# A change to a kernel

A Trainium2 kernel in raw Bass. Each change is traced through the code before it is run; then its result is given, and at the end why.

## The inputs

The reference program's inputs, by name, type and shape:

~~~text
x: float32 [2, 2048, 512]
cond_1024: float32 [2, 512]
L0_cond_Wm: float32 [512, 3072]
L0_cond_bm: float32 [3072]
L0_cond_Lam_re: float32 [128]
L0_cond_Lam_im: float32 [128]
L0_cond_B_re: float32 [128, 512]
L0_cond_B_im: float32 [128, 512]
L0_cond_C_re: float32 [512, 128]
L0_cond_C_im: float32 [512, 128]
L0_cond_D_diag: float32 [512]
L0_cond_log_step: float32 [128]
L0_cond_Wc: float32 [512, 1024]
L0_cond_bc: float32 [1024]
L0_cond_W1: float32 [512, 2048]
L0_cond_b1: float32 [2048]
L0_cond_W2: float32 [2048, 512]
L0_cond_b2: float32 [512]
L1_cond_ln_g: float32 [512]
L1_cond_ln_b: float32 [512]
L1_cond_Wg: float32 [512, 512]
L1_cond_bg: float32 [512]
L1_cond_Wb: float32 [512, 512]
L1_cond_bb: float32 [512]
L1_cond_Wqkv: float32 [1536, 512]
L1_cond_bqkv: float32 [1536]
L1_cond_Wp: float32 [512, 512]
L1_cond_bp: float32 [512]
L1_cond_W1: float32 [2048, 512]
L1_cond_b1: float32 [2048]
L1_cond_W2: float32 [512, 2048]
L1_cond_b2: float32 [512]
~~~

## The kernel

This version passes the check below. Parts that the changes do not touch are left out, as marked.

~~~python
import concourse.bass as bass
from concourse import mybir
from contextlib import ExitStack
B, L, D = 2, 2048, 512
OPERAND_STEP = 128
P = 128
KT = D // P
FF = 2048
FT = FF // P
HEADS, HD = 16, 32
HG = P // HD
NG = HEADS // HG
CH = 512
NCH = L // CH
# ... lines 15 to 60 left out
def prep_stage(nc, sb, sem, psum, a, ident, columns, s5, x, wgb, lent, vec_dram):
# ... lines 62 to 77 left out
    ld_ssm, ld_cond, ld_row, ld_wc, ld_wgb = (sem(f"prep_ld_{n}") for n in ("ssm", "cond", "row", "wc", "wgb"))
# ... lines 79 to 94 left out
    with nc.Block() as block:
        @block.sync
        def _(sp):
            sp.dma_start(cond[:, :], a["cond_1024"]).then_inc(ld_cond, 16)
            for n, name in enumerate(("Lam_re", "Lam_im", "log_step")):
                sp.dma_start(lam[:, n:n + 1], a["L0_cond_" + name].rearrange("(p o) -> p o", o=1)).then_inc(ld_ssm, 16)
            for n, name in enumerate(("B_re", "B_im")):
                sp.dma_start(b_in[:, n, :], a["L0_cond_" + name]).then_inc(ld_ssm, 16)
            for n, name in enumerate(("C_re", "C_im")):
# ... lines 104 to 107 left out
            for b in range(B):
                for at, n, name in ((0, 6, "L0_cond_bm"), (6, 2, "L0_cond_bc"), (8, 1, "L1_cond_bg"), (9, 1, "L1_cond_bb")):
                    sp.dma_start(mod[b:b + 1, at:at + n, :], rows(a[name], n)).then_inc(ld_row, 16)
                for at, name in enumerate(("L1_cond_ln_g", "L1_cond_ln_b")):
                    sp.dma_start(ln_gb[b:b + 1, at:at + 1, :], rows(a[name], 1)).then_inc(ld_row, 16)
            sp.dma_start(wc[:, :, :], a["L0_cond_Wc"].rearrange("(k p) n -> p k n", p=P)).then_inc(ld_wc, 16)
            for n, name in enumerate(("Wg", "Wb")):
# ... lines 115 to 132 left out
        def _(pe):
# ... lines 134 to 145 left out
            for group, first in enumerate(range(0, 10, SIDE)):
                if group == 0:
                    pe.wait_ge(ld_wm[0], 32)
                    pe.wait_ge(ld_wm[1], 32)
                if group == 1:
# ... lines 151 to 157 left out
                if group == 2:
# ... lines 159 to 182 left out
        def _(act):
# ... lines 184 to 189 left out
            for n, times in enumerate((2.0, -2.0)):
# ... lines 191 to 315 left out
def s5_stage(nc, sb, sem, psum, a, ident, columns, s5, x, ahead, w1_stage, y_first, vec_dram, y_dram):
# ... lines 317 to 345 left out
    def sync(sp):
# ... lines 347 to 361 left out
        for piece, tile in enumerate(w1_stage[:2]):
# ... lines 363 to 468 left out
    def vector(dve):
# ... lines 470 to 527 left out
        for c in range(STEPS):
# ... lines 529 to 539 left out
            for n, (v, table) in enumerate(((re, cos), (im, sin), (im, cos), (re, sin))):
                dve.tensor_tensor(prod[:, n, :], v, table[:, :], ALU.mult).then_inc(prod_ready, 1)
            dve.wait_ge(prod_ready, 4 * (c + 1))
            for n, out in enumerate((re, im)):
# ... lines 544 to 548 left out
            for n, (v, table) in enumerate(((re, cos), (im, sin), (im, cos), (re, sin))):
# ... lines 550 to 555 left out
    def gpsimd(pool):
        def turn(c):
            for n, op in enumerate((ALU.add, ALU.subtract)):
# ... lines 559 to 562 left out
        def turn_back(c):
            for n, op in enumerate((ALU.subtract, ALU.add)):
# ... lines 565 to 595 left out
def ffn_stage(nc, sb, sem, psum, a, ident, columns, state_space, ahead, w1_middle, later, stage, y_first, vec_dram, y_dram, z_dram):
# ... lines 597 to 639 left out
    def held(w, p):
        return next((n, pieces.index((w, p))) for n, pieces in enumerate(HELD) if (w, p) in pieces)
# ... lines 642 to 650 left out
        tile, before = held(w, p)
        if before:
            engine.wait_ge(w_ld[tile], 16 * before)
    def wait_split(engine, w, p):
        if (w, p) in LO_DVE:
            engine.wait_ge(wlo_dve, LO_DVE.index((w, p)) * FP + 1)
        else:
            engine.wait_ge(wlo_pool, FP * (POOL.index((w, p)) + 1))
# ... lines 659 to 930 left out
    def gpsimd(pool):
# ... lines 932 to 942 left out
        for n, (w, p) in enumerate(POOL):
# ... lines 944 to 978 left out
def load_max_rows(sp, queries, neg_rows, signal):
    row = queries[3 * HD:3 * HD + 1, :, :].bitcast(F32).rearrange("o h (t r i) -> o (h t) r i", r=4, i=32)
    for r in range(4):
        sp.dma_start(row[:, :, r, :], neg_rows[32 * r:32 * r + HG * TT, :].bitcast(F32)).then_inc(signal, 16)
def qkv_stage(nc, sb, sem, psum, a, ident, columns, feed, ahead, w1_middle, later, wq, rows_0, first, z_dram, sum_dram, q_dram, k_dram, v_dram):
    NC = B * NCH
# ... lines 985 to 1037 left out
    def sync(sp):
        sp.dma_start(bp_all[:, :], a["L1_cond_bp"].rearrange("(o d) -> o d", o=1).broadcast_to((P, D))).then_inc(bp_ld, 16)
        def load_rows(tile, dram, row, part, at, signal):
            src = dram.rearrange("e (g h d) t -> e g d h t", h=HG, d=HD)[part, 0, :, :, at:at + tile.shape[2]]
            sp.dma_start(tile[row * HD:(row + 1) * HD, :, :].bitcast(F32), src).then_inc(signal, 16)
        def step(c, n, nxt, search):
            begins, ends = (isinstance(c, int) and c == at for at in (NCH, NC - 1))
# ... lines 1045 to 1048 left out
            if ends:
                sp.wait_ge(v_ready, TT * (NC - 1))
                for row, part in enumerate((0, 0, 1)):
                    load_rows(first["queries1"], q_dram, row, part, CH, second_ld)
            for m in range(NM):
# ... lines 1054 to 1061 left out
                for part, tile in enumerate((o_hi[m % NO], o_lo[m % NO])):
# ... lines 1063 to 1067 left out
            for t in range(TT):
                if ends and t == 1:
# ... lines 1070 to 1157 left out
    def vector(dve):
# ... lines 1159 to 1180 left out
        def step(c, n, nxt, search):
            todo = [] if search is None else list(range(sum(map(sum, LOOKS[:search])), sum(map(sum, LOOKS[:search + 1]))))
            def find(number):
                for _ in range(number):
                    j = todo.pop(0)
                    kc, qt, h = product(j)
                    at = h * TT + qt
                    dve.wait_ge(max_ready, j + 1)
                    dve.tensor_reduce(first["part_max"][:, at, kc:kc + 1], psum[:, MX[j % 3], :], AX.X, ALU.max).then_inc(max_read, 1)
            for m in range(NM):
                if nxt is not None and m == 2:
                    moments(c + 1, nxt)
                if nxt is not None and m == 3:
                    gather_moments(c + 1)
                if nxt is not None and m == 5:
                    inverse(c + 1)
                if nxt is not None and m == 6:
                    normalise(c + 1, nxt)
                find(0 if search is None else LOOKS[search][m])
                dve.wait_ge(ohi_ready, NM * c + m + 1)
                dve.scalar_tensor_tensor(out=o_lo[m % NO][:, :], in0=psum[:, QK + m % 3, :], scalar=b_col[:, m:m + 1],
                                         in1=o_hi[m % NO][:, :].bitcast(F32), op0=ALU.add, op1=ALU.subtract).then_inc(olo_ready, 1)
            if nxt is None:
                dve.wait_ge(clear, 1)
                dve.wait_ge(max_read, HG * TT * NCH)
                negate_maxima(dve, first, turning, 0, row_ready)
            if nxt is not None:
                split(c + 1, nxt, (0, 1))
            for t in range(TT):
                take_values(c, t)
                if t == 0 and nxt is not None:
                    split(c + 1, nxt, (2, 3))
        dve.sem_inc(norm_ready, 1)
        dve.sem_inc(stat, MOMENT_STEPS)
        dve.sem_inc(ln_chain, INVERSE_STEPS)
        dve.sem_inc(uhi_ready, KT)
        dve.sem_inc(z_ld[0], 16)
        for stored in v_st:
            dve.sem_inc(stored, 16)
        dve.memset(first["maxima"][:, :], 0.0).then_inc(clear, 1)
        dve.wait_ge(consts, 10)
        dve.wait_ge(bv_ready, 1)
        steps(dve, step)
    def gpsimd(pool):
        def set_ones():
            feed["rows_read"](pool)
            pool.wait_ge(biased, 1)
            pool.wait_ge(ulo_ready, KT * (NCH + 1) + U_FREE)
            pool.memset(first["keys"][3 * HD:P, :, :].bitcast(F32), 1.0).then_inc(row_ones, 1)
            for tile in (first["queries"], first["queries1"]):
                pool.memset(tile[3 * HD:P, :, :].bitcast(F32), 0.0).then_inc(row_ones, 1)
            pool.wait_ge(row_ones, 3)
        def add_bias(c, n, rows):
            pool.wait_ge(norm_ready, c + 1)
            for t in range(TT):
                added = pool.tensor_tensor(z[n][:, t, :], rows[:, t, :], bp_all[:, :], ALU.add)
            added.then_inc(biased, 1)
        def split(c, n):
            for k in range(KT):
                pool.wait_ge(uhi_ready, KT * c + k + 1)
                pool.tensor_tensor(u_lo[n][:, k, :], u[k % 2][:, :], u_hi[n][:, k, :].bitcast(F32), ALU.subtract).then_inc(ulo_ready, 1)
        def step(c, n, nxt, search):
            if isinstance(c, int) and c == NCH:
                set_ones()
            if nxt is not None:
                add_bias(c + 1, nxt, z[nxt])
                split(c + 1, nxt)
        pool.wait_ge(bp_ld, 16)
        pool.wait_ge(wt_tp, 3 * KT)
        add_bias(0, 0, rows_0)
        steps(pool, step)
    return {"sync": sync, "tensor": tensor, "scalar": scalar, "vector": vector, "gpsimd": gpsimd}
def attention_stage(nc, sb, sem, psum, a, ident, spare, wp, later, first, q_dram, k_dram, v_dram, att_dram):
    R = 3 * HD
    NKT = L // P
    NKC = L // CH
    BLOCKS = NG * B * NCH
    PAIRS = NKT // 2
    NPROB, NPAIR, NQ = 6, 5, 3
    MAXES = HG * TT * NKC
    UNITS = HG * NKT
    AV_LAG, SUM_LAG = 3, 8
# ... lines 1263 to 1268 stand in the diff
    FIRST_TURN = 14
    sb("att_pad", [P, OPERAND_STEP - HD])
    keys = [first["keys"]] + [sb(f"keys{b}", [P, HG, L], F32R) for b in range(1, B)]
    queries = [first["queries"], first["queries1"]] + [sb(f"queries{n}", [P, HG, CH], F32R) for n in range(2, NQ)]
    values = [sb(f"values{b}", [P, NKT, P]) for b in range(B)]
    probs = [sb(f"probs{n}", [P, HG, CH]) for n in range(NPROB)]
    pair = [sb(f"pair{n}", [P, HG, CH]) for n in range(NPAIR - 1)] + [spare]
    ones = sb("att_ones", [P, HD])
    part_max, maxima = first["part_max"], first["maxima"]
    rows = sb("att_rows", [HG * TT, P], F32R)
    (o_sum, att), den = first["outs"], sb("den", [P, CH])
    v_st, v_stores = first["v_st"], 16 * ((TT // 2) * B * NCH + 1)
    summed = sb("summed", [P, CH])
    inv = sb("den_inverse", [P, CH // HD])
    att_hi, att_lo = sb("att_hi", [P, CH], F32R), sb("att_lo", [P, CH], F32R)
    k_ld = [[sem(f"k_ld{b}{half}") for half in range(2)] for b in range(B)]
    v_ld = [sem(f"v_ld{b}") for b in range(B)]
    q_ld, row_ld = [sem(f"q_ld{n}") for n in range(NQ)], sem("row_ld")
    att_st, consts = sem("att_st"), sem("att_consts")
    ones_ld, wp_ld, rows_zero = sem("ones_ld"), sem("wp_ld"), sem("queries_rows_zero")
    sc_ready, exp_ready = sem("scores_ready"), sem("exp_ready")
    av_ready, pair_ready, folded, sums_ready = sem("av_ready"), sem("pair_ready"), [sem(f"pairs_folded{n}") for n in range(2)], sem("sums_ready")
    max_ready, max_read, max_final, neg_ready = (sem(n) for n in ("max_ready", "max_read", "max_final", "neg_ready"))
    o_copied, den_turned, att_ready = (sem(n) for n in ("o_copied", "den_turned", "att_ready"))
    inverted, spread = sem("den_inverted"), sem("inverse_spread")
    weighed, att_split, half_made = sem("att_weighed"), sem("att_split"), sem("half_made")
    SC, MX, OUT = 0, 3, 7
    NMX = 4
    def place(count):
        w = count % (B * NCH)
        return w // 2 % B, w // (2 * B) * 2 + w % 2
    def group(count):
        return count // (B * NCH)
    def query_loads(count):
        return 64 * (count // NQ + (1 if count % NQ else 0))
    def searched(tile):
        return min((RATE + 1) * tile, RATE * tile + AHEAD, MAXES * (BLOCKS - 1))
    def fold_wait(engine, n):
        engine.wait_ge(folded[n % 2], 16 * (n // 2 + 1))
    SUMMED_AT = {2 * group[-1] + 1 + SUM_LAG: g for g, group in enumerate(GROUPS[:DIRECT])}
    WP_AT = (BLOCKS - 1) * NKT + 3
    WP_SLOTS = [(MAXES + 1) * (BLOCKS - 1) + k + sum(1 for tile in SUMMED_AT if tile <= WP_AT + k) for k in range(KT)]
    wt_tp, whi_ready, wlo_ready = (sem(f"p_{n}") for n in ("wt_tp", "whi", "wlo"))
    def turn_of(tile):
        if tile == FIRST_TURN:
            return 1
        if tile % NKT == TURN_KT and 1 < tile // NKT + 1 < BLOCKS:
            return tile // NKT + 1
        return None
    def sync(sp):
        def load_keys(g, b, half, n):
            src = k_dram.rearrange("e (g h d) t -> e g d h t", h=HG, d=HD)
            at, n_tok = half * (L // 2), L // 2
            sp.dma_start(keys[b][n * HD:(n + 1) * HD, :, at:at + n_tok].bitcast(F32),
                         src[n % 2, g, :, :, b * L + at:b * L + at + n_tok]).then_inc(k_ld[b][half], 16)
        def load_values(g, b):
            sp.dma_start(values[b][:, :, :],
                         v_dram[b * L:(b + 1) * L, g * P:(g + 1) * P].rearrange("(n p) c -> p n c", p=P)).then_inc(v_ld[b], 16)
        def load_queries(count, row):
            src = q_dram.rearrange("e (g h d) t -> e g d h t", h=HG, d=HD)
            b, chunk = place(count)
            at = b * L + chunk * CH
            sp.dma_start(queries[count % NQ][row * HD:(row + 1) * HD, :, :].bitcast(F32),
                         src[row // 2, group(count), :, :, at:at + CH]).then_inc(q_ld[count % NQ], 16)
        def clear_row(count):
            zero, row = (queries[count % NQ][n:n + 1, :, :].bitcast(F32) for n in (R + 1, R))
            sp.dma_start(row, zero).then_inc(q_ld[count % NQ], 16)
        def load_max_row(count):
            sp.wait_ge(neg_ready, count)
            row = queries[count % NQ][R:R + 1, :, :].bitcast(F32).rearrange("o h (t i) -> o (h t) i", i=P)
            sp.dma_start(row, rows[:, :].bitcast(F32)).then_inc(row_ld, 16)
        def store(count):
            b, chunk = place(count)
            g = group(count)
            sp.wait_ge(att_ready, count + 2)
            for part, tile in enumerate((att_hi, att_lo)):
                sp.dma_start(att_dram[part, g * P:(g + 1) * P, b * L + chunk * CH:b * L + (chunk + 1) * CH],
                             tile[:, :].bitcast(F32)).then_inc(att_st, 16)
        sp.sem_inc(att_st, 32)
        for half in range(2):
            sp.sem_inc(k_ld[0][half], 48)
        sp.sem_inc(q_ld[1], 64)
        for stored in v_st:
            sp.wait_ge(stored, 16 * ((TT // 2) * NCH + 1))
        load_values(0, 0)
        for b in range(1, B):
            sp.dma_start(keys[b][R:P, :, :].bitcast(F32), keys[0][R:P, :, :].bitcast(F32)).then_inc(ones_ld, 16)
        sp.wait_ge(rows_zero, 1)
        for row in range(3):
            load_queries(2, row)
        clear_row(2)
        for half in range(2):
            for n in range(3):
                load_keys(0, 1, half, n)
        for stored in v_st:
            sp.wait_ge(stored, v_stores)
        load_values(0, 1)
        def ends(count):
            return count >= 0 and place(count)[1] == NCH - 1 and group(count) < NG - 1
        def scored(count, tiles):
            sp.wait_ge(sc_ready, UNITS * count + HG * tiles)
        for count in range(BLOCKS):
            b, g = place(count)[0], group(count)
            renewed = count + NQ - 1
            for row in range(3):
                scored(count, 1 + 3 * row)
                if count > 0 and renewed < BLOCKS:
# ... lines 1376 to 1400 stand in the diff
                    sp.dma_start(wp[:, :, :], a["L1_cond_Wp"].rearrange("(m p) k -> p m k", p=P)).then_inc(wp_ld, 16)
                else:
                    sp.wait_ge(wt_tp, KT)
                sp.wait_ge(att_st, 32 * (BLOCKS - B * NCH + B * ahead + 2))
                later["load_result"](sp, 0, ahead)
                if ahead == 0:
                    sp.wait_ge(av_ready, NKT * count)
                    later["load_rows"](sp, 0, 0)
        scored(BLOCKS - 1, NKT)
        store(BLOCKS - 2)
        later["load_rows"](sp, 0, 1)
        later["load_vectors"](sp)
        store(BLOCKS - 1)
    def tensor(pe):
        items = [0]
        def ring_slot():
            number = items[0]
            items[0] += 1
            if number >= NMX:
                pe.wait_ge(max_read, number - NMX + 1)
            return psum[:, MX + number % NMX, :]
        def search(s):
            count, j = s // MAXES + 1, s % MAXES
            kc, qt, h = j // (HG * TT), j // HG % TT, j % HG
            b, _ = place(count)
            if j == 0:
                pe.wait_ge(q_ld[count % NQ], query_loads(count))
            if j in (0, MAXES // 2):
                pe.wait_ge(k_ld[b][2 * j // MAXES], 48 * (group(count) + 1))
            nc.tensor.matmul(ring_slot(), queries[count % NQ][:, h, qt * P:(qt + 1) * P],
                             keys[b][:, h, kc * CH:(kc + 1) * CH], start=True, stop=True).then_inc(max_ready, 1)
        def turn(count):
            pe.wait_ge(max_final, count)
            nc.tensor.transpose(ring_slot()[0:HG * TT, 0:P], maxima[:, 0:HG * TT], ident[:, :]).then_inc(max_ready, 1)
        def score(count, kt, h):
            if kt == 0 and h == 0 and count > 0:
                pe.wait_ge(row_ld, 16 * count)
            unit = UNITS * count + HG * kt + h
            if unit >= 3:
                pe.wait_ge(exp_ready, unit - 2)
            nc.tensor.matmul(psum[:, SC + unit % 3, :], keys[place(count)[0]][:, h, kt * P:(kt + 1) * P],
                             queries[count % NQ][:, h, :], start=True, stop=True).then_inc(sc_ready, 1)
        def weigh(tile):
            count, kt = tile // NKT, tile % NKT
            b, _ = place(count)
            pe.wait_ge(exp_ready, HG * (tile + 1))
            if kt == 0:
                pe.wait_ge(o_copied, count + 1)
                pe.wait_ge(v_ld[b], 16 * (group(count) + 1))
            for h in range(HG):
                mm = nc.tensor.matmul(psum[h * HD:(h + 1) * HD, OUT, :], values[b][:, kt, h * HD:(h + 1) * HD],
                                      probs[tile % NPROB][:, h, :], start=(kt == 0), stop=(kt == NKT - 1))
            mm.then_inc(av_ready, 1)
        def turn_weight(k):
            pe.wait_ge(wp_ld, 16)
            slot = ring_slot()
            for m in range(KT):
                mm = pe.transpose(slot[:, m * P:(m + 1) * P], wp[:, m, k * P:(k + 1) * P], ident[:, :])
            mm.then_inc(wt_tp, 1)
        def total(g):
            first_pair, last_pair = GROUPS[g][0], GROUPS[g][-1]
            if g < DIRECT:
                fold_wait(pe, FOLDS[last_pair])
                addends = [pair[last_pair % NPAIR]]
            elif g == DIRECT:
                pe.wait_ge(pair_ready, last_pair + 1)
                addends = [pair[first_pair % NPAIR], pair[last_pair % NPAIR]]
            else:
                pe.wait_ge(pair_ready, first_pair + 1)
                pe.wait_ge(exp_ready, UNITS * BLOCKS)
                addends = [pair[first_pair % NPAIR], probs[2 * last_pair % NPROB], probs[(2 * last_pair + 1) % NPROB]]
            slot = ring_slot()
            for n, addend in enumerate(addends):
                for h in range(HG):
                    mm = nc.tensor.matmul(slot[h * HD:(h + 1) * HD, :], ones[:, :], addend[:, h, :],
                                          start=(n == 0), stop=(n == len(addends) - 1))
            mm.then_inc(sums_ready, 1)
        for tile in range(BLOCKS * NKT):
            count, kt = tile // NKT, tile % NKT
            found = range(searched(tile), searched(tile + 1))
# ... lines 1481 to 1485 left out
            for h in range(HG):
                score(count, kt, h)
# ... lines 1488 to 1499 left out
        weigh(BLOCKS * NKT - 2)
        total(DIRECT)
        weigh(BLOCKS * NKT - 1)
        total(DIRECT + 1)
    def scalar(act):
# ... lines 1505 to 1516 left out
        for tile in range(BLOCKS * NKT):
            count, kt = tile // NKT, tile % NKT
            if tile >= NPROB:
                act.wait_ge(av_ready, tile - NPROB + 1)
                act.wait_ge(pair_ready, (tile - NPROB) // 2 + 1)
            for h in range(HG):
                unit = HG * tile + h
                act.wait_ge(sc_ready, unit + 1)
                act.activation(probs[tile % NPROB][:, h, :], psum[:, SC + unit % 3, :], ACT.Exp).then_inc(exp_ready, 1)
                if count > 0 and kt == 1 and h == 1:
                    copy_out(count - 1)
                if count > 1 and kt == 3 and h == 1:
                    split_high(count - 2)
            if WP_AT <= tile < WP_AT + KT:
                k = tile - WP_AT
                act.wait_ge(wt_tp, k + 1)
                act.activation(later["wt_hi"][:, k, :], psum[:, MX + WP_SLOTS[k] % NMX, :], ACT.Copy).then_inc(whi_ready, 1)
        split_high(BLOCKS - 2)
        copy_out(BLOCKS - 1)
        split_high(BLOCKS - 1)
    def vector(dve):
        dve.memset(queries[2][R:P, :, :].bitcast(F32), 0.0).then_inc(rows_zero, 1)
        dve.memset(ones[:, :], float(D) ** 0.5).then_inc(consts, 1)
        items, maxed, last_sum = [0], [0], [0]
        def ring_slot():
            items[0] += 1
            return psum[:, MX + (items[0] - 1) % NMX, :]
        def max_slot():
            maxed[0] += 1
            dve.wait_ge(max_ready, maxed[0])
            return ring_slot()
        def find(s):
            count, j = s // MAXES + 1, s % MAXES
            kc, qt, h = j // (HG * TT), j // HG % TT, j % HG
            if j == 0 and count > 1:
                dve.wait_ge(max_final, count - 1)
            dve.tensor_reduce(part_max[:, h * TT + qt, kc:kc + 1], max_slot(), AX.X, ALU.max).then_inc(max_read, 1)
            if j == MAXES - 1:
                dve.wait_ge(max_read, items[0])
                if count > 1:
                    dve.wait_ge(neg_ready, count - 1)
                dve.tensor_reduce(maxima[:, 0:HG * TT], part_max[:, :, :], AX.X, ALU.max).then_inc(max_final, 1)
        def negate(count):
            if count > 1:
                dve.wait_ge(row_ld, 16 * (count - 1))
            dve.tensor_scalar(rows[:, :], max_slot()[0:HG * TT, 0:P], -1.0, None, ALU.mult).then_inc(neg_ready, 1)
            dve.wait_ge(neg_ready, count)
            dve.sem_inc(max_read, 1)
        def gather(g):
            count = GROUPS[g][0] // PAIRS
            dve.wait_ge(sums_ready, g + 1)
            slot = ring_slot()
            if GROUPS[g][0] % PAIRS == 0:
                if count > 0:
                    dve.wait_ge(den_turned, count)
                dve.tensor_copy(summed[:, :], slot).then_inc(max_read, 1)
            else:
                dve.wait_ge(max_read, last_sum[0])
                dve.tensor_tensor(summed[:, :], slot, summed[:, :], ALU.add).then_inc(max_read, 1)
            last_sum[0] = items[0]
        def split_weight(k):
            slot = ring_slot()
            dve.wait_ge(whi_ready, k + 1)
            dve.tensor_tensor(later["wt_lo"][:, k, :], slot, later["wt_hi"][:, k, :].bitcast(F32), ALU.subtract).then_inc(wlo_ready, 1)
            dve.wait_ge(wlo_ready, k + 1)
            dve.sem_inc(max_read, 1)
        def turn_sums(count):
            dve.wait_ge(max_read, last_sum[0])
            dve.wait_ge(att_ready, count + 1)
            if count == 0:
                dve.wait_ge(v_st[1], v_stores)
            dve.transpose(att[:, :], summed[:, :]).then_inc(den_turned, 1)
        def invert(count):
            dve.wait_ge(den_turned, count + 1)
            dve.reciprocal(inv[:, :], att[:, :].rearrange("p (c j) -> p c j", j=HD)[:, :, 0]).then_inc(inverted, 1)
        def spread_inverse(count):
            dve.wait_ge(inverted, count + 1)
            dve.transpose(den[:, :].rearrange("p (c j) -> p c j", j=HD),
                          inv[:, :].unsqueeze(2).broadcast_to((P, CH // HD, HD))).then_inc(spread, 1)
        for tile in range(BLOCKS * NKT):
            count, kt = tile // NKT, tile % NKT
            found = range(searched(tile), searched(tile + 1))
            if turn_of(tile) is not None:
# ... lines 1600 to 1608 stand in the diff
                gather(SUMMED_AT[tile])
            for s in found[2:]:
                find(s)
            if WP_AT <= tile < WP_AT + KT:
                split_weight(tile - WP_AT)
        gather(DIRECT)
        gather(DIRECT + 1)
        turn_sums(BLOCKS - 1)
        invert(BLOCKS - 1)
        spread_inverse(BLOCKS - 1)
    def gpsimd(pool):
        pool.sem_inc(att_ready, 1)
        def normalise(count):
            pool.wait_ge(spread, count + 1)
            pool.wait_ge(o_copied, count + 2)
            pool.tensor_tensor(att[:, :], o_sum[:, :], den[:, :], ALU.mult).then_inc(weighed, 1)
        def split_result(count):
            pool.wait_ge(att_split, count + 1)
            pool.tensor_tensor(att_lo[:, :], att[:, :], att_hi[:, :].bitcast(F32), ALU.subtract).then_inc(att_ready, 1)
        def fold(number):
            n = FOLDS[number]
            pool.wait_ge(pair_ready, number + 1)
            if n > 0 and number - 1 in FOLDS:
                fold_wait(pool, n - 1)
            if n >= 2:
                fold_wait(pool, n - 2)
            pool.dma_start(pair[number % NPAIR][:, :, :], pair[(number - 1) % NPAIR][:, :, :],
                           accum_op=ALU.add).then_inc(folded[n % 2], 16)
        for number in range(PAIRS * BLOCKS - 1):
# ... lines 1638 to 1644 stand in the diff
            if old >= 0 and GROUPS[OF[old]][-1] == old:
                pool.wait_ge(sums_ready, OF[old] + 1)
            elif old >= 0:
                fold_wait(pool, FOLDS[old + 1])
            target, even, odd = pair[number % NPAIR], probs[2 * number % NPROB], probs[(2 * number + 1) % NPROB]
            nth = GROUPS[OF[number]].index(number)
# ... lines 1651 to 1657 stand in the diff
            if nth == 1 and number in FOLDS:
                fold(number)
            if nth == 0 and number > 0 and len(GROUPS[OF[number - 1]]) == 4:
                fold(number - 1)
        split_result(BLOCKS - 2)
        normalise(BLOCKS - 1)
        split_result(BLOCKS - 1)
    def scores_done(engine):
        engine.wait_ge(sc_ready, UNITS * BLOCKS)
    def banks_read(engine):
        engine.wait_ge(max_read, (MAXES + 1) * (BLOCKS - 1) + KT + len(GROUPS))
        engine.wait_ge(o_copied, BLOCKS + 1)
    def weights_ready(engine):
        engine.wait_ge(wlo_ready, KT)
    def stored(engine):
        engine.wait_ge(att_st, 32 * (BLOCKS + 1))
    return {"sync": sync, "tensor": tensor, "scalar": scalar, "vector": vector, "gpsimd": gpsimd, "scores_done": scores_done, "banks_read": banks_read, "weights_ready": weights_ready, "stored": stored}
def project_stage(nc, sb, sem, psum, a, attention, later, vec_dram, att_dram, sum_dram, out):
    wt_hi, wt_lo = (sb(f"wp_{n}", [P, KT, D], F32R) for n in ("hi", "lo"))
    att_hi, att_lo = [sb("p_att_hi0", [P, KT, CH], F32R)], [sb("p_att_lo0", [P, KT, CH], F32R)]
    att_hi.append(sb("p_att_hi1", [P, KT, CH], F32R))
    z_second = sb("p_z1", [P, TT, D])
    sb("p_between", [P, HG * TT * NCH + 3 * 32 + 2 * D + OPERAND_STEP - HD])
    gain = [sb(f"gain{b}", [P, D]) for b in range(B)]
    shift = [sb(f"shift{b}", [P, D]) for b in range(B)]
    slope = [sb(f"p_slope{b}", [P, TT, D]) for b in range(B)]
    h = [sb("p_h0", [P, TT, D])]
    att_lo.append(sb("p_att_lo1", [P, KT, CH], F32R))
    z = [sb("p_z0", [P, TT, D]), z_second]
    h.append(sb("p_h1", [P, TT, D]))
    result = [sb(f"p_result{b}", [P, TT, D]) for b in range(B)]
    stats = sb("p_stats", [P, TT, 6])
    moment = [sb(f"p_moment{b}", [P, TT, 2]) for b in range(B)]
    root, var, square = (sb(f"p_{n}", [P, TT]) for n in ("root", "var", "square"))
    rough, inv = ([sb(f"p_{n}{b}", [P, TT]) for b in range(B)] for n in ("rough", "inv"))
    gain_ld, shift_ld = sem("p_gain_ld"), sem("p_shift_ld")
    att_ld, z_ld, out_st = ([sem(f"p_{n}{b}") for b in range(B)] for n in ("att_ld", "z_ld", "out_st"))
    last_st = [sem(f"p_last_st{t}") for t in range(TT)]
    sum_ready, h_ready, stat, aggregated = (sem(f"p_{n}") for n in ("sum", "h", "stat", "aggregated"))
    var_ready, root_ready, inverse = sem("p_var_ready"), sem("p_root_ready"), sem("p_inverse")
    slope_ready, scaled_ready, moved_ready, result_ready = (sem(f"p_{n}") for n in ("slope", "scaled", "moved", "result"))
    late_ready = sem("p_late")
    H_FREE = B * TT
    INVERSE = 4
    LAST, HALF = B * NCH - 1, TT // 2
    def chunk(dram, i, b):
        return dram[b, i * CH:(i + 1) * CH].rearrange("(t p) d -> p t d", p=P)
    def load_result(sp, i, b):
        for part, tile in enumerate((att_hi[b], att_lo[b])):
            sp.dma_start(tile[:, :, :].bitcast(F32),
                         att_dram[part, :, b * L + i * CH:b * L + (i + 1) * CH].rearrange("(k p) t -> p k t", p=P)).then_inc(att_ld[b], 16)
    def load_rows(sp, i, b):
        sp.dma_start(z[b][:, :, :], chunk(sum_dram, i, b)).then_inc(z_ld[b], 16)
    def load_vectors(sp):
        for b in range(B):
            sp.dma_start(gain[b][:, :], vec_dram[V_GAIN_1, b:b + 1, :].broadcast_to((P, D))).then_inc(gain_ld, 16)
        for b in range(B):
            sp.dma_start(shift[b][:, :], vec_dram[V_SHIFT_1, b:b + 1, :].broadcast_to((P, D))).then_inc(shift_ld, 16)
    later.update(wt_hi=wt_hi, wt_lo=wt_lo, load_result=load_result, load_rows=load_rows, load_vectors=load_vectors)
    def steps(step):
        order = [(i, b) for i in range(NCH) for b in range(B)]
        for previous, at in zip([None] + order, order):
            step(*at, previous)
    def sync(sp):
        def store(i, b):
            sp.wait_ge(result_ready, TT * (B * i + b + 1))
            sp.dma_start(chunk(out, i, b), result[b][:, :, :]).then_inc(out_st[b], 16)
        attention["stored"](sp)
        def step(i, b, previous):
            if i < NCH - 1:
                sp.wait_ge(h_ready, TT * (B * i + b + 1) + H_FREE)
                load_result(sp, i + 1, b)
                load_rows(sp, i + 1, b)
            if previous:
                store(*previous)
        steps(step)
        for t in range(TT):
            if t < HALF:
                sp.wait_ge(result_ready, TT * LAST + t + 1)
            else:
# ... lines 1738 to 2026 left out
~~~

## The check

Each version is built for the chip and then run in the instruction-level simulator with its race detector on. The run must end, and the outputs must be finite and agree with the reference within bounds. A version can fail by a data race, a semaphore race, a deadlock, NaN or inf, wrong values, a read of memory that it has not written, or a refusal by the build. The simulator fills memory that was never written with NaN and refuses most reads of bytes that still belong to an earlier tile. The race detector takes semaphore waits and drains, with what follows from them, as order. Queue order serves between TensorE's matmuls and transposes, except in the row-tile case below; on another engine it does not order a compute instruction's write after an earlier compute instruction's read, whatever the distance. It also counts as data races, when nothing orders them, two engines on one PSUM bank and 32-partition quadrant, reads included; two matmuls from different row tiles of one tiling mode into one bank and quadrant; and two Pool instructions in which different Q7 cores both read or both write the same 16 partitions, the cores being counted from each operand's start partition. A wait on an engine's compute instruction covers its earlier compute instructions. Most reads of SBUF or PSUM bytes last written under another tensor's name are refused, padding included.

## Change 1, to the kernel above

~~~diff
--- before.py
+++ after.py
@@ -1263,6 +1263,7 @@
     GROUPS = [tuple(PAIRS * count + p for p in group) for count in range(BLOCKS)
               for group in (((0, 1, 2, 3), (4, 5, 6, 7)) if count < BLOCKS - 1 else ((0, 1), (2, 3), (4, 5), (6, 7)))]
     DIRECT = len(GROUPS) - 2
+    FOURS = [g for g, group in enumerate(GROUPS) if len(group) == 4]
     OF = {number: g for g, group in enumerate(GROUPS) for number in group}
     FOLDS = {number: n for n, number in enumerate(number for group in GROUPS[:DIRECT] for number in group[1:])}
     RATE, AHEAD, TURN_KT = 4, 20, 12
@@ -1376,25 +1377,33 @@
                     load_queries(renewed, row)
                     if row == 2:
                         clear_row(renewed)
-                if ends(count - 1):
-                    scored(count, 2 + 3 * row)
-                    load_keys(group(count - 1) + 1, place(count - 1)[0], 1, row)
-                if row == 0 and ends(count - 2):
-                    scored(count, 3)
+                if row == 0 and ends(count - 1):
+                    scored(count, 2)
+                    load_keys(group(count - 1) + 1, place(count - 1)[0], 0, 2)
+                if row == 1 and ends(count - 2):
+                    scored(count, 5)
                     sp.wait_ge(av_ready, NKT * (count - 1))
                     load_values(group(count - 2) + 1, place(count - 2)[0])
+            if ends(count - 1):
+                scored(count, 8)
+                load_keys(group(count - 1) + 1, place(count - 1)[0], 1, 0)
             if count > 1:
                 scored(count, 9)
                 store(count - 2)
             if ends(count):
-                for n in range(2):
-                    scored(count, 10 + n)
-                    load_keys(g + 1, b, 0, n)
+                scored(count, 10)
+                load_keys(g + 1, b, 0, 0)
+            if ends(count - 1):
+                scored(count, 11)
+                load_keys(group(count - 1) + 1, place(count - 1)[0], 1, 1)
             if count < BLOCKS - 1:
                 load_max_row(count + 1)
             if ends(count):
                 scored(count, 14)
-                load_keys(g + 1, b, 0, 2)
+                load_keys(g + 1, b, 0, 1)
+            if ends(count - 1):
+                scored(count, 14)
+                load_keys(group(count - 1) + 1, place(count - 1)[0], 1, 2)
             if count >= BLOCKS - B:
                 ahead = count - (BLOCKS - B)
                 if ahead == 0:
@@ -1600,9 +1609,9 @@
                 negate(turn_of(tile))
             for s in found[0:2]:
                 find(s)
-            if count > 0 and kt == 9:
+            if count > 0 and kt == 11:
                 turn_sums(count - 1)
-            if count > 0 and kt == 11:
+            if count > 0 and kt == 13:
                 invert(count - 1)
                 spread_inverse(count - 1)
             if tile in SUMMED_AT:
@@ -1638,7 +1647,7 @@
             count, p = number // PAIRS, number % PAIRS
             if p == 2 and count > 1:
                 split_result(count - 2)
-            if p == 6 and count > 0:
+            if p == (7 if count < BLOCKS - 1 else 6) and count > 0:
                 normalise(count - 1)
             pool.wait_ge(exp_ready, 2 * HG * (number + 1))
             old = number - NPAIR
@@ -1651,7 +1660,7 @@
             if nth == 3:
                 pool.tensor_tensor(target[:, 0:HG // 2, :], even[:, 0:HG // 2, :], odd[:, 0:HG // 2, :], ALU.add).then_inc(half_made, 1)
                 fold(number - 1)
-                pool.wait_ge(half_made, OF[number] + 1)
+                pool.wait_ge(half_made, FOURS.index(OF[number]) + 1)
                 pool.tensor_tensor(target[:, HG // 2:HG, :], even[:, HG // 2:HG, :], odd[:, HG // 2:HG, :], ALU.add).then_inc(pair_ready, 1)
             else:
                 pool.tensor_tensor(target[:, :, :], even[:, :, :], odd[:, :, :], ALU.add).then_inc(pair_ready, 1)
~~~

### Trace

1. Hunks in order.
 - `FOURS`: a list of the indices of groups with four members.
 - sync: the six reloads of `keys[b]` are spread out. Half 0 row 2 moves to the next block, half 1 rows to thresholds 8, 11, 14; `load_values` moves from row 0 to row 1. Touches `keys`, `values`, `k_ld`, `v_ld`.
 - vector: `turn_sums` moves from kt 9 to kt 11, `invert`/`spread_inverse` from 11 to 13. Touches `summed`, `att`, `inv`, `den`, `den_turned`, `inverted`, `spread`.
 - gpsimd: `normalise` at p 7, or 6 in the last block. Touches `att`, `o_sum`, `den`, `weighed`.
 - gpsimd: the `half_made` wait uses `FOURS.index`.

2. Constants: TT=4, NKT=16, BLOCKS=32, PAIRS=8, UNITS=64, MAXES=64. `place` gives b = 0,0,1,1,0,0,1,1 and chunk 0,1,0,1,2,3,2,3 over w=0..7. `ends` therefore holds at w=5 (b=0) and w=7 (b=1) for groups 0 to 2. `searched` settles at 4*tile+20, so the search for block n+1 begins near tile 16n-5 and ends by tile 16n+11.

3. Key loads, count of increments. For `ends(5)`: block 5 issues half 0 row 0 at `scored(5, 10)` and row 1 at `scored(5, 14)`. Block 6 issues half 0 row 2 at `scored(6, 2)`, then half 1 rows 0, 1, 2 at 8, 11, 14. Each half gets three DMAs of 16, so `k_ld[0][0]` and `k_ld[0][1]` go from 48 to 96, which `48 * (group(count) + 1)` expects for count 8. Rows 0, 1, 2 each appear once per half, so no partition is left holding the old group.

4. Can a load overwrite keys still being read? Half 0 is kt 0 to 7. `scored(5, 10)` is `sc_ready >= 320 + 40`, past kt 9 of block 5, the last block scoring keys[0] of group 0. Searches of block 5 ended at tile 75, earlier in PE order, and the wait covers earlier PE instructions. Half 1 is loaded in block 6, when all of block 5's scores are covered. The search for block 8 begins at tile 107 (block 6, kt 11). It waits for 96 before touching half 0, and for 96 on half 1 at j=32, tile 115 (block 7, kt 3). For w=7 the figures shift by two blocks: `ends(7)`, searched for count 10 from tile 139 (block 8, kt 11). Both sides of the reuse are ordered.

5. Can an early increment satisfy an old wait? The first increment to 64 follows `scored(5, 10)`; the 48 wait for count 5 was passed at tile 59. The next wait is 96, the full total of every increment issued so far on that semaphore, so partial completions cannot fake it. The Trainium skill warns that only the full count means landed, and the full count is demanded.

6. Could the later loads deadlock? PE stops at block 6 kt 11 until half 0 is in; its last row needs only `scored(6, 2)`. Before that, sync must pass `load_max_row(6)` in block 5, with `neg_ready` 6 from the turn at kt 12 of block 5. At block 7 kt 3 PE needs half 1 row 2, issued after `scored(6, 11)`, `load_max_row(7)` and `scored(6, 14)`. The turn for block 7 comes at block 6 kt 12, after half 0 is in. `store(4)` in block 6 waits `att_ready >= 6`, from `split_result(4)` at p 2 of block 6. Nothing there awaits a later PE tile, so sync advances.

7. `load_values`: at count 7, row 1, `scored(7, 5)` then `av_ready >= 96`, all weighing through block 5, the last user of values[0] in group 0. It is needed at block 8 kt 0 under `v_ld`. The wait travels with the moved block.

8. Vector timing against `summed`. `SUMMED_AT` is 2*last+9: the first group of block c falls at kt 15 of block c, the second at kt 7 of block c+1. `turn_sums(c)` at kt 11 of block c+1 lies between kt 7 and kt 15. The last block differs: group 62 = (248, 249) gives tile 507 = 496+11, the very same kt 11. Does that gather overwrite `summed` before it is turned? In the code `turn_sums(count - 1)` precedes `if tile in SUMMED_AT`, and gather(62) has `dve.wait_ge(den_turned, count)` with count 31, met by `turn_sums(30)`. Earlier program order plus that wait close the collision. `last_sum[0]` at that moment still belongs to gather(61).

9. `att`, `inv`, `den`: `turn_sums(c)` waits `att_ready >= c+1`, which `split_result(c-1)` supplies at p 2 of block c+1. That split follows `normalise(c-1)`, which waited on `spread`. So the previous readers of `att`, `den` and `inv` are finished through one chain, regardless of kt.

10. Does pool at p 7 deadlock? Block c, number 8c+7: `normalise(c-1)` waits `spread >= c`, given by DVE at kt 13. Pool has completed number 8c+6, hence `pair_ready` 8c+7. ACT at tile 16c+13 needs only 8c+4, so PE and ACT reach kt 13. DVE needs no total beyond kt 7 by then. In block 31, `range(PAIRS * BLOCKS - 1)` ends at 254, so p 7 never occurs; p 6 is used. There DVE must pass gather(62) at kt 11, needing total(62), which needs the fold of 249, issued at p 1. ACT's last tile 511 needs `pair_ready` 253 and number 253 (p 5) gives 254. No loop closes, and all 32 normalises occur: 30 at p 7, one at p 6, one at the tail.

11. Does the later `normalise` race with `copy_out` rewriting `o_sum` at kt 1 of the next block? The body of `copy_out` lies in omitted lines. Even before the change, ACT's printed wait at tile 16c+17 is `pair_ready` 8c+6, i.e. number 8c+5, which precedes the old p 6 normalise. The printed waits thus did not supply this order in the passing kernel; an omitted wait must, though whether it names `weighed` is not visible. `split_high(count-2)` at kt 3 follows `normalise(count-2)` at p 7 of the preceding block, so a `weighed` wait is satisfiable.

12. `half_made`: GROUPS has 62 groups of four as indices 0..61, then four pairs. `FOURS.index(g)` equals g, so the value waited for is g+1 as before; nth==3 occurs only in those groups. The hunk is inert. Pool's operands stay on partitions from 0, so each Q7 core keeps its own partitions.

13. Forecast: the riskiest access is `turn_sums(30)` reading `summed` in tile 507, where gather(62) also writes it; the printed order and `den_turned` 31 close it. Key reloads keep 48 per half with score waits ahead. The residual doubt is the unseen `copy_out` wait. A pass is expected.

Verdict before the run: it passes the check (chance of passing: 87 in 100).

### Result

The version passed the check. It also gave the right result on a Trainium2 chip.

## Why change 1 passed

A near version deadlocked:

~~~text
DeadlockException: Deadlock detected!
simulate(): machine quiescent with 9 timeline(s) still parked — deadlock:
  Core 0: PL waits for ACT, ACT waits for PL.
  The program has branches, so an instruction said to be still to come may never run.
  Core 0: PL is stuck at I-33812 (TensorTensor, kernel.py:1635): att_split (Sem134) is 30 and must be >= 31. ACT I-26893 (Activation, kernel.py:1524) would add 1, but comes 1 instruction after I-26892, where ACT is stuck; 1 more instruction would add to it.
[cut]
~~~

From that version to this one:

~~~diff
--- before.py
+++ after.py
@@ -1264,4 +1264,5 @@
               for group in (((0, 1, 2, 3), (4, 5, 6, 7)) if count < BLOCKS - 1 else ((0, 1), (2, 3), (4, 5), (6, 7)))]
     DIRECT = len(GROUPS) - 2
+    FOURS = [g for g, group in enumerate(GROUPS) if len(group) == 4]
     OF = {number: g for g, group in enumerate(GROUPS) for number in group}
     FOLDS = {number: n for n, number in enumerate(number for group in GROUPS[:DIRECT] for number in group[1:])}
@@ -1647,5 +1648,5 @@
             if p == 2 and count > 1:
                 split_result(count - 2)
-            if p == 7 and count > 0:
+            if p == (7 if count < BLOCKS - 1 else 6) and count > 0:
                 normalise(count - 1)
             pool.wait_ge(exp_ready, 2 * HG * (number + 1))
@@ -1660,5 +1661,5 @@
                 pool.tensor_tensor(target[:, 0:HG // 2, :], even[:, 0:HG // 2, :], odd[:, 0:HG // 2, :], ALU.add).then_inc(half_made, 1)
                 fold(number - 1)
-                pool.wait_ge(half_made, OF[number] + 1)
+                pool.wait_ge(half_made, FOURS.index(OF[number]) + 1)
                 pool.tensor_tensor(target[:, HG // 2:HG, :], even[:, HG // 2:HG, :], odd[:, HG // 2:HG, :], ALU.add).then_inc(pair_ready, 1)
             else:
~~~

The place most easily broken is the last block. `for number in range(PAIRS * BLOCKS - 1)` stops at number 254. Block 31 covers 248 to 254, so p runs 0 to 6 and p 7 never comes. `normalise(30)` is due in that block, and `if p == (7 if count < BLOCKS - 1 else 6) and count > 0` issues it at number 254. With the 30 calls at p 7 in blocks 1 to 30 and `normalise(BLOCKS - 1)` after the loop, all 32 run.

The near version tested `p == 7` alone, so `normalise(30)` was missing. The Pool queue then reached `split_result(BLOCKS - 2)`, whose `pool.wait_ge(att_split, count + 1)` needs 31; the message says 30. ACT is stuck one instruction before the Activation that would add the 31st. That is likely `split_high(30)` behind a wait for the missing product; its body is left out. Pool would issue its next `normalise` only after this split, so neither moves.

The deciding rule comes from the code: a call keyed to a loop position runs only if the loop reaches it. The two FOURS hunks are inert: the 62 groups of four have indices 0 to 61, so `FOURS.index(OF[number])` equals `OF[number]`. The passing kernel, using p 6 in every block after the first, was safe.

The trace in hindsight. The forecast was right. Step 10 decided it: the range ends at 254, p 7 never occurs in block 31, p 6 is used and all 32 normalises occur (30 + 1 + 1). Step 4 is false in "Searches of block 5 ended at tile 75": s = 319 lies in the range 316 to 319 of tile 74. The conclusion stands, since tile 74 also precedes `scored(5, 10)`. Step 11 rested on left-out lines: the bodies of `copy_out` and `split_high` are not printed. The pass, with the race detector on, settles that doubt for this version: the later `normalise` does not race with the rewrite of `o_sum`. The right result on the chip is a separate run.

To carry over. When a call is moved to a later position inside a loop body, check that the last, shortened trip still reaches that position, and count the calls against the waits placed after the loop.
